# A change to a kernel

A Trainium2 kernel in raw Bass. Each change is traced through the code before it is run; then its result is given, and at the end why.

## The inputs

The reference program's inputs, by name, type and shape:

~~~text
L0_attn_x: float32 [2, 1024, 128]
L0_attn_in_proj_w: float32 [512, 128]
L0_attn_conv_w: float32 [256, 1, 4]
L0_attn_conv_b: float32 [256]
L0_attn_x_proj_w: float32 [96, 256]
L0_attn_dt_proj_w: float32 [256, 64]
L0_attn_dt_proj_b: float32 [256]
L0_attn_A_log: float32 [256, 16]
L0_attn_Dp: float32 [256]
L0_attn_out_proj_w: float32 [128, 256]
L0_ffn_weight: float32 [128, 128]
L0_ffn_bias: float32 [128]
L1_attn_A_log: float32 [16]
L1_attn_B: float32 [16, 128]
L1_attn_C: float32 [128, 16]
L1_attn_D: float32 [128]
L1_attn_W_delta: float32 [128, 128]
L1_attn_b_delta: float32 [128]
L1_ffn_Wr: float32 [128, 8]
L1_ffn_norm_w: float32 [8, 128]
L1_ffn_Wg: float32 [8, 128, 256]
L1_ffn_Wu: float32 [8, 128, 256]
L1_ffn_Wd: float32 [8, 256, 128]
L1_ffn_f_norm: float32 [128]
L1_ffn_fWg: float32 [128, 64]
L1_ffn_fWu: float32 [128, 64]
L1_ffn_fWd: float32 [64, 128]
~~~

## The kernel

This version passes the check below. Parts that the changes do not touch are left out, as marked.

~~~python
from contextlib import ExitStack
import concourse.bass as bass
from concourse import mybir
F32 = mybir.dt.float32
F32R = mybir.dt.float32r
F16 = mybir.dt.float16
BF16 = mybir.dt.bfloat16
F8 = mybir.dt.float8e4
U32 = mybir.dt.uint32
ALU = mybir.AluOpType
ACT = mybir.ActivationFunctionType
AX = mybir.AxisListType
P = 128
BATCH, LENGTH = 2, 1024
TOKENS = BATCH * LENGTH
CHUNK = 512
BLOCKS = CHUNK // P
CHUNKS = TOKENS // CHUNK
PER_BATCH = LENGTH // CHUNK
HALVES = 2
INNER = HALVES * P
STATE = 16
RANK = 64
TAPS = 4
EXPERTS = 8
# ... lines 26 to 28 left out
LN_EPS = 1e-5
RMS_EPS = 1e-6
RING = 3
STEPS = CHUNKS * STATE
# ... lines 33 to 38 stand in the diff
    "out_proj": HALVES * P, "ffn_w": P, "ffn_b": P, "l1_b": STATE, "l1_c": P, "l1_d": 1, "l1_delta": P,
    "l1_delta_b": 1, "l1_a_log": 1, "router": EXPERTS, "norm_w": EXPERTS, "f_norm": 1,
# ... lines 41 to 48 left out
class Marks:
    def __init__(self, sem, names):
        self.sem, self.names = sem, names.split()
        assert len(set(self.names)) == len(self.names)
    def done(self, c, name):
        return c * len(self.names) + self.names.index(name) + 1
def build(nc, x_t, params, w_gate, w_up, w_down, b_dram, weight_dram, out):
    with ExitStack() as ctx:
        def sb(name, shape, dt=F32):
            return ctx.enter_context(nc.sbuf_tensor(name, shape, dt))
        def bank(name):
            return ctx.enter_context(nc.psum_tensor(name, [P, 512], F32))
        def sem(name):
            return ctx.enter_context(nc.semaphore(name))
        par = sb("par", [P, PARAM_COLS])
        def par_of(name):
            a, w = AT[name]
            return par[:, a:a + w]
        ident = par_of("ident")
# ... lines 68 to 80 left out
        l1_rate = sb("l1_rate", [STATE, 1])
# ... lines 82 to 84 left out
        ffn_half = sb("ffn_half", [P, P], F8)
# ... lines 86 to 92 stand in the diff
        hidden = sb("hidden", [P, 2, 2, CHUNK])
        weight_row = sb("weight_row", [P, GROUP, CHUNK])
        acc_t = sb("acc_t", [P, CHUNK])
        x1 = sb("x1", [P, BLOCKS, P])
        acc = acc_t[:, :].rearrange("p (j d) -> p j d", j=BLOCKS)
        hn = x1
# ... lines 99 to 102 left out
        sp_relu = weight_row[:, 0:2, :]
        yg_t = hidden[:, 0, :, :]
        l1_ln = l1_abs = gelu[:, 0, 0, :]
        l1_exp = gelu[:, 0, 1, :]
        l1_relu = gelu[:, 1, 0, :]
        l1_sp = l1_t = gelu[:, 1, 1, :]
        l1_step, l1_decay = gelu[0:STATE, 2, 0, :], gelu[0:STATE, 2, 1, :]
# ... lines 110 to 115 left out
        sp_exp = sb("sp_exp", [P, HALVES, CHUNK])
        sp_ln = sp_abs
        delta = sb("delta", [P, 2, HALVES, CHUNK])
        du = sb("du", [P, 2, HALVES, CHUNK])
        y = sb("y", [P, 2, BLOCKS, INNER])
        b_row = sb("b_row", [P, 2, 2, CHUNK])
        decay = sb("decay", [P, RING, HALVES, CHUNK])
        drive = sb("drive", [P, RING, HALVES, CHUNK])
        state = sb("state", [P, 2, HALVES, CHUNK])
# ... lines 125 to 131 stand in the diff
        x1_q = sb("x1_q", [P, CHUNK], F8)
        ffn_out = sb("ffn_out", [P, BLOCKS, P], F16)
        r2 = x2 = x1_bias
        x2_t = sb("x2_t", [P, CHUNK])
        l1_state = sb("l1_state", [STATE, 2, CHUNK])
        mean_sq = sb("mean_sq", [P, BLOCKS])
        rms = sb("rms", [P, BLOCKS])
        rms_inv = sb("rms_inv", [P, BLOCKS])
        scale3 = sb("scale3", [P, BLOCKS])
        shift3 = sb("shift3", [P, BLOCKS])
        x3 = sb("x3", [P, BLOCKS, P])
# ... lines 143 to 147 left out
        exps = sb("exps", [P, BLOCKS, EXPERTS])
# ... lines 149 to 160 left out
        late = sb("late", [P, BLOCKS, EXPERTS])
        kept = sb("kept", [P, BLOCKS])
        weight0 = sb("weight0", [P, BLOCKS, EXPERTS])
        net_weight = sb("net_weight", [P, BLOCKS, NETS])
        weight, overflow = net_weight[:, :, 0:EXPERTS], net_weight[:, :, EXPERTS]
        weight_t = sb("weight_t", [NETS, CHUNK])
        weight_sum = sb("weight_sum", [P, BLOCKS])
# ... lines 168 to 174 stand in the diff
        ps_pre = bank("ps_pre")
        ps_h = [bank("ps_h0"), bank("ps_h1")]
        ps_g = [bank("ps_g0"), bank("ps_g1")]
        ps_u = [bank("ps_u0"), bank("ps_u1")]
        ps_acc = bank("ps_acc")
        loaded_first = sem("loaded_first")
        loaded_x = [sem(f"loaded_x{c}") for c in range(CHUNKS)]
# ... lines 182 to 185 left out
        stored = sem("stored")
        pool_const = sem("pool_const")
        setup_dve = Marks(sem("setup_dve"), "diag zero skip_diag rate ones clip small_a clip_half half_a "
                          "big small mask diff mix cast before l1_diag side_g side_u")
        setup_act = Marks(sem("setup_act"), "a_exp l1_exp conv0 conv1")
        setup_pe = Marks(sem("setup_pe"), "conv0 conv1")
        split_dve = sem("split_dve")
        pre_pe = Marks(sem("pre_pe"), "conv0 conv1 res0 res1 low crows dt0 dt1 skip0 skip1")
        pre_act = Marks(sem("pre_act"), "u0 u1 gate0 gate1 low crows abs0 relu0 abs1 relu1 exp0 exp1 ln0 ln1 y0 y1")
        pre_dve = Marks(sem("pre_dve"), "t0 a0 b0 t1 a1 b1 delta0 delta1 du0 du1")
        rows_out = sem("rows_out")
        rows_in = [sem(f"rows_in{i}") for i in range(2)]
        decay_act = sem("decay_act")
        drive_pool = sem("drive_pool")
        state_dve = sem("state_dve")
        carry_dve = sem("carry_dve")
# ... lines 202 to 211 stand in the diff
        gelu_act = sem("gelu_act")
        weighted_pool = sem("weighted_pool")
        up_pe = sem("up_pe")
# ... lines 215 to 223 stand in the diff
            return c // PER_BATCH, c % PER_BATCH * CHUNK
        def block_of(ap, j):
# ... lines 226 to 265 stand in the diff
            sp.dma_start(par[:, 0:FIRST_COLS], params[:, 0:FIRST_COLS]).then_inc(loaded_first, 16)
            for c in range(CHUNKS):
# ... lines 268 to 275 left out
            def pair(m):
                c, n = divmod(2 * m, STATE)
                if m >= 2:
                    sp.wait_ge(drive_pool, 2 * (m - 2) + 2)
# ... lines 280 to 283 left out
            def pre(c, k):
                if k == 2:
                    after(sp, pre_act, c, "low")
                    if c >= 2:
                        for i in range(2):
                            sp.wait_ge(rows_in[i], 16 * STATE // 4 * (c - 1))
                    sp.dma_start(b_dram[c % 2], low[RANK:RANK + STATE, c % 2, :]).then_inc(rows_out, 16)
            def step(c, n):
                g = c * STATE + n
                if g == 0:
                    pair(0)
# ... lines 295 to 301 stand in the diff
                    sp.dma_start(weight_dram[:, :], weight_t[:, :]).then_inc(weights_out, 16)
            def rows(c, i):
                if i == 0:
                    sp.wait_ge(weights_out, 16 * (c + 1))
                if c or i:
                    sp.wait_ge(weighted_pool, NETS * c + GROUP * i)
                elif i == 0:
                    after(sp, setup_pe, 0, "conv1")
# ... lines 310 to 315 stand in the diff
            run(pre=pre, step=step, tail=tail, rows=rows, fin=fin)
            sp.wait_ge(stored, 16 * CHUNKS)
        @block.tensor
        def _(pe):
            mm, turn = nc.tensor.matmul, nc.tensor.transpose
# ... lines 321 to 393 left out
            def tail(c, k):
                q = c % 2
                b, t0 = tokens(c)
                if k == 0:
                    after(pe, tail_dve, c, "yg")
                    if c:
                        pe.wait_ge(hidden_dve, NETS * c)
                        pe.wait_ge(gelu_act, NETS * c)
                    for h in range(HALVES):
# ... lines 403 to 409 stand in the diff
                        mm(block_of(ps_u[1][:, :], j), x_in[:, b, t:t + P], ident, start=True, stop=False)
# ... lines 411 to 423 left out
                if k == 4:
# ... lines 425 to 429 left out
                    mm(ps_u[0][:, :], par_of("l1_delta"), x2_t[:, :], start=True, stop=True).then_inc(tail_pe.sem, 1)
                    mm(ps_u[1][0:STATE, :], par_of("l1_b"), x2_t[:, :], start=True, stop=True).then_inc(tail_pe.sem, 1)
# ... lines 432 to 455 stand in the diff
                        mm(o, before[:, :], picked[:, j, :], start=True, stop=False)
                        for i in range(j):
# ... lines 458 to 466 stand in the diff
                    if released:
# ... lines 468 to 471 left out
                return last
# ... lines 473 to 480 stand in the diff
                        pe.wait_ge(loaded_down, 16)
                else:
                    pe.wait_ge(gelu_act, m)
                if e < EXPERTS:
                    layer_in(ps_g, "wg", e, None).then_inc(gate_pe, 1)
                else:
                    mm(ps_g[0][0:SIDE, :], side_g[:, :], hn_t[:, :], start=True, stop=True).then_inc(gate_pe, 1)
            def up(c, e):
                m = NETS * c + e
# ... lines 490 to 496 stand in the diff
                    mm(ps_u[0][0:SIDE, :], side_u[:, :], hn_t[:, :], start=True, stop=True).then_inc(up_pe, 1)
            def down(c, e):
# ... lines 499 to 505 left out
                else:
# ... lines 507 to 512 stand in the diff
                last.then_inc(fin_pe.sem, 1)
# ... lines 514 to 516 left out
        def _(act):
            def do(marks, out_, in_, func, **kw):
                nc.scalar.activation(out_, in_, func, **kw).then_inc(marks.sem, 1)
            def copy(marks, out_, in_, **kw):
# ... lines 521 to 526 stand in the diff
                for h in range(HALVES):
                    after(act, setup_pe, 0, f"conv{h}")
                    copy(setup_act, conv_proj[:, h, :, :], ps_h[h][:, :].rearrange("p (k d) -> p k d", k=TAPS))
            def pre(c, k):
                q = c % 2
                if k == 0:
                    for h in range(HALVES):
                        after(act, pre_pe, c, f"conv{h}")
                        if c and h == 0:
                            after(act, pre_dve, c - 1, "du1")
                            after(act, pre_pe, c - 1, "skip1")
                        do(pre_act, u[:, h, :], ps_pre[:, :], ACT.Silu, bias=conv_b[:, h:h + 1])
                if k == 1:
                    for g in range(2):
                        after(act, pre_pe, c, f"res{g}")
                        if c >= 2 and g == 0:
# ... lines 543 to 548 stand in the diff
                        act.wait_ge(rows_out, 16 * (c - 1))
                    copy(pre_act, low[:, q, :], ps_pre[0:RANK + STATE, :])
                if k == 3:
                    after(act, pre_pe, c, "crows")
                    if c >= 2:
                        act.wait_ge(y_dve, 2 * STATE * (c - 1))
                    copy(pre_act, c_rows[:, q, :, :], ps_pre[:, 0:BLOCKS * STATE].rearrange("p (j n) -> p j n", j=BLOCKS))
                if k == 4:
                    for h in range(HALVES):
                        after(act, pre_pe, c, f"dt{h}")
                        do(pre_act, sp_abs[:, h, :], ps_pre[:, :], ACT.Abs, bias=dt_b[:, h:h + 1])
                        if c and h == 0:
                            after(act, pre_dve, c - 1, "delta1")
                        do(pre_act, sp_relu[:, h, :], ps_pre[:, :], ACT.Relu, bias=dt_b[:, h:h + 1])
                    for h in range(HALVES):
                        after(act, pre_act, c, f"abs{h}")
                        do(pre_act, sp_exp[:, h, :], sp_abs[:, h, :], ACT.Exp, scale=-1.0)
                    for h in range(HALVES):
                        after(act, pre_act, c, f"exp{h}")
                        do(pre_act, sp_ln[:, h, :], sp_exp[:, h, :], ACT.Ln, bias=1.0)
                if k == 5:
                    for g in range(2):
                        after(act, pre_pe, c, f"skip{g}")
                        if c >= 2 and g == 0:
                            after(act, tail_pe, c - 2, "yg1")
                        copy(pre_act, y[:, q, 2 * g:2 * g + 2, :], ps_pre[:, :].rearrange("p (j d) -> p j d", j=2))
            def step(c, n):
# ... lines 576 to 582 left out
# ... lines 583 to 588 stand in the diff
                        act.wait_ge(down_pe, NETS * c)
                    for h in range(HALVES):
# ... lines 591 to 648 stand in the diff
                if m >= GROUP:
                    act.wait_ge(hidden_dve, m - GROUP + 1)
                if e < EXPERTS:
                    for f in range(2):
                        last = nc.scalar.activation(gelu[:, m % GROUP, f, :], ps_g[f][:, :], ACT.Gelu)
# ... lines 654 to 676 stand in the diff
                    after(pool, pre_dve, c, "du1")
# ... lines 678 to 680 left out
# ... lines 681 to 704 stand in the diff
                pool.wait_ge(weights_in, 16 * (m // GROUP + 1))
# ... lines 706 to 714 stand in the diff
            def do(marks, ins):
                ins.then_inc(marks.sem, 1)
            def own(marks, c, name):
                dve.wait_ge(marks.sem, marks.done(c, name))
# ... lines 719 to 751 left out
                do(setup_dve, v.tensor_copy(before[:, :], par_of("before")))
# ... lines 753 to 757 left out
            def split(e):
                norm = par_of("norm_w")[:, e:e + 1]
                for i, (kind, loaded) in enumerate((("wg", loaded_gate), ("wu", loaded_up))):
                    dve.wait_ge(loaded, 16)
                    high, low_part = (x[:, e, :] for x in w_in[kind])
                    v.tensor_scalar(high, w_loaded[kind][:, e, :], norm, None, ALU.mult).then_inc(split_dve, 1)
# ... lines 764 to 790 stand in the diff
                    after(dve, pre_act, c, "y1")
                else:
                    dve.wait_ge(y_dve, 2 * g)
                for i in range(2):
                    dve.wait_ge(turned_pe, 2 * g + i + 1)
                    for jj in range(2):
                        j = 2 * i + jj
                        last = v.scalar_tensor_tensor(y[:, c % 2, j, :], ps_h[i][:, jj * INNER:(jj + 1) * INNER],
                                                      c_rows[:, c % 2, j, n:n + 1], y[:, c % 2, j, :], ALU.mult, ALU.add)
                    last.then_inc(y_dve, 1)
            def step(c, n):
                g = c * STATE + n
                first = c % PER_BATCH == 0
                dve.wait_ge(drive_pool, g + 1)
                cc, nn = divmod(g - 2, STATE)
                if g >= 2 and cc % PER_BATCH == 0:
                    dve.wait_ge(carry_dve, (cc // PER_BATCH) * STATE + nn + 1)
                for h in range(HALVES):
                    dve.wait_ge(decay_act, 2 * g + h + 1)
                    if not first:
# ... lines 811 to 825 stand in the diff
                do(marks, last)
                own(marks, c, st)
# ... lines 828 to 836 stand in the diff
                q = c % 2
                if k == 0:
                    dve.wait_ge(y_dve, 2 * STATE * (c + 1))
                    do(tail_dve, v.tensor_tensor(y[:, q, :, :], y[:, q, :, :], res_gate[:, q, :, :], ALU.mult))
# ... lines 841 to 856 stand in the diff
                    own(tail_dve, c, "a")
# ... lines 858 to 864 stand in the diff
                    first = c % PER_BATCH == 0
# ... lines 866 to 887 stand in the diff
                    own(tail_dve, c, "lg")
# ... lines 889 to 894 stand in the diff
# ... lines 895 to 909 left out
                    for pick, i in ((pick1, 0), (pick2, 1)):
                        do(tail_dve, v.tensor_tensor(pick[:, :, :], index,
# ... lines 912 to 918 stand in the diff
                    do(tail_dve, v.scalar_tensor_tensor(late[:, :, :], counts, float(CAPACITY), picked[:, :, :],
# ... lines 920 to 936 left out
            def join(c, e):
# ... lines 938 to 940 left out
                if m >= 2:
                    dve.wait_ge(down_pe, m - 1)
                for f in range(2 if e < EXPERTS else 1):
                    w = P if e < EXPERTS else SIDE
# ... lines 945 to 967 stand in the diff
# ... lines 968 to 1019 left out
~~~

## The check

Each version is built for the chip and then run in the instruction-level simulator with its race detector on. The run must end, and the outputs must be finite and agree with the reference within bounds. A version can fail by a data race, a semaphore race, a deadlock, NaN or inf, wrong values, a read of memory that it has not written, or a refusal by the build. The simulator fills memory that was never written with NaN and refuses most reads of bytes that still belong to an earlier tile.

## Change 1, to the kernel above

~~~diff
--- before.py
+++ after.py
@@ -33,6 +33,7 @@
 LEAD = 2
 GROUP = 3
 NETS = EXPERTS + 1
+EXP_LN = "natural_log_exp_and_others"
 PARAMS = {
     "ident": P, "conv_w": HALVES * TAPS, "conv_b": HALVES, "dt_b": HALVES, "a_log": HALVES * STATE,
     "skip": HALVES, "in_x": HALVES * P, "in_res": INNER, "x_proj": HALVES * 96, "dt_proj": INNER,
@@ -86,7 +87,7 @@
         ffn_q = sb("ffn_q", [P, P], F16)
         before = sb("before", [P, P], BF16)
         ones = sb("ones", [P, P], BF16)
-        minus_half = sb("minus_half", [P, BLOCKS])
+        eps = sb("eps", [P, 2])
         side_g = sb("side_g", [P, SIDE])
         side_u = sb("side_u", [P, SIDE])
         gelu = sb("gelu", [P, GROUP, 2, CHUNK])
@@ -125,7 +126,7 @@
         carry = sb("carry", [P, HALVES, STATE])
         stats = sb("stats", [P, BLOCKS, 6])
         moments = sb("moments", [P, BLOCKS, 2])
-        var_eps = sb("var_eps", [P, BLOCKS])
+        var_log = sb("var_log", [P, BLOCKS])
         rstd = sb("rstd", [P, BLOCKS])
         shift = sb("shift", [P, BLOCKS])
         x1_bias = sb("x1_bias", [P, BLOCKS, P])
@@ -168,7 +169,7 @@
         x_weight = sb("x_weight", [P, BLOCKS])
         stats4 = sb("stats4", [P, BLOCKS, 6])
         moments4 = sb("moments4", [P, BLOCKS, 2])
-        var_eps4 = sb("var_eps4", [P, BLOCKS])
+        var_log4 = sb("var_log4", [P, BLOCKS])
         rstd4 = sb("rstd4", [P, BLOCKS])
         shift4 = sb("shift4", [P, BLOCKS])
         result = sb("result", [P, BLOCKS, P])
@@ -202,10 +203,11 @@
         turned_pe = sem("turned_pe")
         y_dve = sem("y_dve")
         tail_pe = Marks(sem("tail_pe"), "yg0 yg1 r1 x1t ffn x2t dlt bx mean r3 hnt logits counts wt")
-        tail_act = Marks(sem("tail_act"), "yg0 yg1 x1 x1q ffn x2 x2t abs relu exp ln step decay x3 hn hnt hi exps wt")
+        tail_act = Marks(sem("tail_act"), "yg0 yg1 l1 rstd1 x1 x1q ffn l2 rstd2 x2 x2t abs exp ln relu step decay "
+                         "l3 rstd3 l4 rms hn hnt hi x3 exps wt")
         tail_dve = Marks(sem("tail_dve"), "yg st1 mo1 sh1 r2 st2 mo2 sh2 t a b sp drive scan st3 mo3 vr msq sh3 inv s3 "
                          "f3 lo lg top cen tot tinv probs sort where wf p1 p2 picked late over kept w0 w wsum xw red psum pbef")
-        tail_pool = Marks(sem("tail_pool"), "v1 rstd1 bias v2 rstd2 v3 rstd3 v4 rms")
+        tail_pool = Marks(sem("tail_pool"), "bias")
         weights_out = sem("weights_out")
         weights_in = sem("weights_in")
         gate_pe = sem("gate_pe")
@@ -215,9 +217,8 @@
         hidden_dve = sem("hidden_dve")
         down_pe = sem("down_pe")
         fin_pe = Marks(sem("fin_pe"), "acc")
-        fin_act = Marks(sem("fin_act"), "acc_t result")
+        fin_act = Marks(sem("fin_act"), "acc_t l rstd result")
         fin_dve = Marks(sem("fin_dve"), "acc st mo sh")
-        fin_pool = Marks(sem("fin_pool"), "v rstd")
         def after(eng, marks, c, name):
             eng.wait_ge(marks.sem, marks.done(c, name))
         def tokens(c):
@@ -226,40 +227,45 @@
             return ap[:, j * P:(j + 1) * P]
         def blocks_of(ap):
             return ap.rearrange("p (j d) -> p j d", j=BLOCKS)
-        PRE_PARTS, TAIL_PARTS = 6, 9
-        SLOTS = [("pre", k, k) for k in range(PRE_PARTS)]
-        SLOTS += [("tail", k, 16 + t) for k, t in enumerate((0, 1, 2, 2, 3, 4, 5, 6, 6))]
-        for i in range(NETS // GROUP):
-            at = 16 + 6 + 3 * i
+        PRE, DELTA, DU = (0, 1, 2, 3, 5, 7), 6.5, 8
+        TAIL = (0.5, 2, 2.5, 3.5, 4, 5.5, 6, 6.5, 7, 7, 8, 8.5, 8.5)
+        GATE, UP, JOIN, DOWN = (8.5, 11, 13), (0.5, 1, 1.5), 0.5, 1
+        SLOTS = [("pre", k, at) for k, at in enumerate(PRE)] + [("delta", 0, DELTA), ("du", 0, DU)]
+        SLOTS += [("tail", k, STATE + at) for k, at in enumerate(TAIL)]
+        for i, at in enumerate(GATE):
+            at += STATE
             SLOTS += [("rows", i, at - (i > 0))]
-            SLOTS += [("gate", GROUP * i + e, at) for e in range(GROUP)]
-            SLOTS += [("up", GROUP * i + e, at + e) for e in range(GROUP)]
-            SLOTS += [("join", GROUP * i + e, at + e + 1) for e in range(GROUP)]
-            SLOTS += [("down", GROUP * i + e, at + e + 2) for e in range(GROUP)]
-        SLOTS += [("fin", 0, 33)]
-        LAST = 16 * CHUNKS + 18
+            for e in range(GROUP):
+                net, up_at = GROUP * i + e, at + UP[e]
+                SLOTS += [("gate", net, at), ("up", net, up_at), ("join", net, up_at + JOIN), ("down", net, up_at + DOWN)]
+        FIN = (0, 0.5, 1)
+        SLOTS += [("fin", k, 2 * STATE + at) for k, at in enumerate(FIN)]
+        SLOTS = sorted(((kind, k, int(2 * at)) for kind, k, at in SLOTS), key=lambda x: -x[2])
+        HALF_STEPS = 2 * STEPS + max(at for _, _, at in SLOTS) - 2 * STATE + 1
         def run(lead=0, **parts):
-            for k in range(PRE_PARTS):
-                if "pre" in parts:
-                    parts["pre"](0, k)
+            def part(kind, c, k):
+                if kind in parts:
+                    parts[kind](c, k)
+            for kind, k, at in sorted(SLOTS, key=lambda x: x[2]):
+                if at < 2 * STATE and kind in ("pre", "delta", "du"):
+                    part(kind, 0, k)
             for g in range(lead):
-                parts["step"](*divmod(g, STATE))
-            for slot in range(LAST):
-                if "step" in parts and slot + lead < STEPS:
-                    parts["step"](*divmod(slot + lead, STATE))
-                if slot == STEPS and "flush" in parts:
-                    parts["flush"](CHUNKS - 1, 0)
-                for kind, k, at in sorted(SLOTS, key=lambda x: -x[2]):
-                    if at < STATE:
-                        c = slot // STATE + 1 if slot % STATE == at else -1
-                        if not 0 < c < CHUNKS:
-                            continue
-                    elif (slot - at) % STATE == 0 and 0 <= (slot - at) // STATE < CHUNKS:
-                        c = (slot - at) // STATE
-                    else:
-                        continue
-                    if kind in parts:
-                        parts[kind](c, k)
+                part("step", *divmod(g, STATE))
+            for half in range(HALF_STEPS):
+                g = half // 2
+                if half % 2 == 0 and g + lead < STEPS:
+                    part("step", *divmod(g + lead, STATE))
+                if half % 2 and g <= STEPS:
+                    part("finish", *divmod(g, STATE))
+                for kind, k, at in SLOTS:
+                    if kind in ("pre", "delta", "du"):
+                        c = (half - at) // (2 * STATE) + 1
+                        if (half - at) % (2 * STATE) == 0 and 0 < c < CHUNKS:
+                            part(kind, c, k)
+                    elif (half - at) % (2 * STATE) == 0:
+                        c = (half - at) // (2 * STATE)
+                        if 0 <= c < CHUNKS:
+                            part(kind, c, k)
         block = ctx.enter_context(nc.Block())
         @block.sync
         def _(sp):
@@ -295,7 +301,7 @@
                 if g % 2 == 0 and g + 2 < STEPS:
                     pair(g // 2 + 1)
             def tail(c, k):
-                if k == 8:
+                if k == 12:
                     after(sp, tail_act, c, "wt")
                     if c:
                         sp.wait_ge(weights_in, 16 * (NETS // GROUP) * c)
@@ -310,6 +316,8 @@
                 sp.dma_start(weight_row[:, :, :], weight_dram[None, GROUP * i:GROUP * (i + 1), :]
                              .broadcast_to([P, GROUP, CHUNK])).then_inc(weights_in, 16)
             def fin(c, k):
+                if k < 2:
+                    return
                 after(sp, fin_act, c, "result")
                 sp.dma_start(out[c * CHUNK:(c + 1) * CHUNK, :].rearrange("(j t) d -> t j d", j=BLOCKS),
                              result[:, :, :]).then_inc(stored, 16)
@@ -403,7 +411,6 @@
                         for j in range(BLOCKS):
                             last = turn(block_of((ps_g[0], ps_u[0])[h][:, :], j), y[:, q, j, h * P:(h + 1) * P], ident)
                         last.then_inc(tail_pe.sem, 1)
-                if k == 1:
                     after(pe, tail_act, c, "yg1")
                     for j in range(BLOCKS):
                         t = TAPS - 1 + t0 + j * P
@@ -432,24 +439,24 @@
                 if k == 5:
                     after(pe, tail_dve, c, "sp")
                     mm(ps_g[1][0:STATE, :], mean_w[:, :], l1_sp[:, :], start=True, stop=True).then_inc(tail_pe.sem, 1)
+                if k == 6:
                     after(pe, tail_dve, c, "scan")
                     for j in range(BLOCKS):
                         mm(block_of(ps_g[0][:, :], j), x2_t[:, j * P:(j + 1) * P], l1_diag[:, :], start=True, stop=False)
                         last = mm(block_of(ps_g[0][:, :], j), l1_state[:, q, j * P:(j + 1) * P],
                                   par_of("l1_c")[0:STATE, :], start=False, stop=True)
                     last.then_inc(tail_pe.sem, 1)
-                if k == 6:
+                if k == 9:
                     after(pe, tail_act, c, "hn")
                     for j in range(BLOCKS):
                         last = turn(block_of(ps_u[0][:, :], j), hn[:, j, :], ident)
                     last.then_inc(tail_pe.sem, 1)
-                if k == 7:
                     after(pe, tail_act, c, "hnt")
                     for j in range(BLOCKS):
                         last = mm(ps_g[1][:, j * EXPERTS:(j + 1) * EXPERTS], hn_t[:, j * P:(j + 1) * P],
                                   par_of("router"), start=True, stop=True)
                     last.then_inc(tail_pe.sem, 1)
-                if k == 8:
+                if k == 11:
                     after(pe, tail_dve, c, "picked")
                     for j in range(BLOCKS):
                         o = ps_u[1][:, j * EXPERTS:(j + 1) * EXPERTS]
@@ -458,9 +465,10 @@
                             mm(o, ones[:, :], picked[:, i, :], start=False, stop=False)
                         last = mm(o, ones[:, :], picked_before[:, :], start=False, stop=True)
                     last.then_inc(tail_pe.sem, 1)
+                if k == 12:
                     after(pe, tail_dve, c, "w")
                     for j in range(BLOCKS):
-                        last = mm(ps_g[1][0:NETS, j * P:(j + 1) * P], net_weight[:, j, :], ident, start=True, stop=True)
+                        last = mm(ps_u[1][0:NETS, j * P:(j + 1) * P], net_weight[:, j, :], ident, start=True, stop=True)
                     last.then_inc(tail_pe.sem, 1)
             def layer_in(banks, kind, e, released):
                 for f in range(2):
@@ -473,8 +481,8 @@
             def gate(c, e):
                 m = NETS * c + e
                 if e == 0:
-                    after(pe, tail_dve, c, "lo")
-                    after(pe, tail_act, c, "wt")
+                    after(pe, tail_dve, c, "lg")
+                    after(pe, tail_act, c, "x3")
                     if c == 0:
                         pe.wait_ge(split_dve, 4 * EXPERTS)
                         after(pe, setup_dve, 0, "side_u")
@@ -490,7 +498,7 @@
                 if e:
                     pe.wait_ge(hidden_dve, m)
                 else:
-                    after(pe, tail_dve, c, "late")
+                    after(pe, tail_act, c, "wt")
                 if e < EXPERTS:
                     layer_in(ps_u, "wu", e, None).then_inc(up_pe, 1)
                 else:
@@ -507,6 +515,8 @@
                     last = mm(ps_acc[:, :], par_of("side_d")[0:SIDE, :], hidden[0:SIDE, m % 2, 0, :], start=False, stop=True)
                 last.then_inc(down_pe, 1)
             def fin(c, k):
+                if k:
+                    return
                 after(pe, fin_act, c, "acc_t")
                 for j in range(BLOCKS):
                     last = turn(block_of(ps_acc[:, :], j), acc_t[:, j * P:(j + 1) * P], ident)
@@ -521,6 +531,7 @@
                 nc.scalar.copy(out_, in_, **kw).then_inc(marks.sem, 1)
             def setup():
                 act.wait_ge(loaded_first, 16)
+                act.wait_ge(pool_const, 3)
                 do(setup_act, decay_rate[:, :, :], par_of("a_log").rearrange("p (h n) -> p h n", h=HALVES), ACT.Exp)
                 act.wait_ge(loaded_rest, 16)
                 do(setup_act, l1_rate[:, :], par_of("l1_a_log")[0:STATE, :], ACT.Exp)
@@ -543,6 +554,7 @@
                             after(act, tail_dve, c - 2, "yg")
                         do(pre_act, res_gate[:, q, 2 * g:2 * g + 2, :],
                            ps_pre[:, :].rearrange("p (j d) -> p j d", j=2), ACT.Silu)
+                    nc.scalar.preload_act_table_set(EXP_LN)
                 if k == 2:
                     after(act, pre_pe, c, "low")
                     if c >= 2:
@@ -583,6 +595,15 @@
                 for h in range(HALVES):
                     nc.scalar.activation(decay[:, g % RING, h, :], delta[:, c % 2, h, :], ACT.Exp,
                                          scale=decay_rate[:, h, n:n + 1]).then_inc(decay_act, 1)
+            def rsqrt(marks, c, log, log_name, in_, eps_, out_):
+                do(marks, log, in_, ACT.Ln, bias=eps_)
+                after(act, marks, c, log_name)
+                do(marks, out_, log, ACT.Exp, scale=-0.5)
+            def normalise(marks, out_, of, scales, shifts):
+                for j in range(BLOCKS):
+                    last = nc.scalar.activation(out_[:, j, :], of(j), ACT.Identity,
+                                                bias=shifts[:, j:j + 1], scale=scales[:, j:j + 1])
+                last.then_inc(marks.sem, 1)
             def tail(c, k):
                 if k == 0:
                     if c:
@@ -591,58 +612,55 @@
                         after(act, tail_pe, c, f"yg{h}")
                         copy(tail_act, yg_t[:, h, :], (ps_g[0], ps_u[0])[h][:, :])
                 if k == 1:
+                    after(act, tail_dve, c, "mo1")
+                    rsqrt(tail_act, c, var_log[:, :], "l1", moments[:, :, 1], eps[:, 0:1], rstd[:, :])
+                if k == 2:
                     after(act, tail_dve, c, "sh1")
-                    for j in range(BLOCKS):
-                        last = nc.scalar.activation(x1[:, j, :], block_of(ps_u[1][:, :], j), ACT.Identity,
-                                                    bias=shift[:, j:j + 1], scale=rstd[:, j:j + 1])
-                    last.then_inc(tail_act.sem, 1)
-                if k == 2:
+                    normalise(tail_act, x1, lambda j: block_of(ps_u[1][:, :], j), rstd, shift)
                     after(act, tail_pe, c, "x1t")
                     copy(tail_act, x1_q[:, :], ps_g[1][:, :], saturate=False)
                     after(act, tail_pe, c, "ffn")
                     copy(tail_act, ffn_out[:, :, :], blocks_of(ps_u[0][:, :]))
                 if k == 3:
+                    after(act, tail_dve, c, "mo2")
+                    rsqrt(tail_act, c, var_log[:, :], "l2", moments[:, :, 1], eps[:, 0:1], rstd[:, :])
+                if k == 4:
                     after(act, tail_dve, c, "sh2")
-                    for j in range(BLOCKS):
-                        last = nc.scalar.activation(x2[:, j, :], r2[:, j, :], ACT.Identity,
-                                                    bias=shift[:, j:j + 1], scale=rstd[:, j:j + 1])
-                    last.then_inc(tail_act.sem, 1)
-                if k == 4:
+                    normalise(tail_act, x2, lambda j: r2[:, j, :], rstd, shift)
                     after(act, tail_pe, c, "x2t")
                     copy(tail_act, x2_t[:, :], ps_g[0][:, :])
                     after(act, tail_pe, c, "dlt")
-                    do(tail_act, l1_abs[:, :], ps_u[0][:, :], ACT.Abs, bias=par_of("l1_delta_b"))
-                    do(tail_act, l1_relu[:, :], ps_u[0][:, :], ACT.Relu, bias=par_of("l1_delta_b"))
+                    do(tail_act, l1_abs, ps_u[0][:, :], ACT.Abs, bias=par_of("l1_delta_b"))
                     after(act, tail_act, c, "abs")
-                    do(tail_act, l1_exp[:, :], l1_abs[:, :], ACT.Exp, scale=-1.0)
+                    do(tail_act, l1_exp, l1_abs, ACT.Exp, scale=-1.0)
                     after(act, tail_act, c, "exp")
-                    do(tail_act, l1_ln[:, :], l1_exp[:, :], ACT.Ln, bias=1.0)
+                    do(tail_act, l1_ln, l1_exp, ACT.Ln, bias=1.0)
+                    do(tail_act, l1_relu, ps_u[0][:, :], ACT.Relu, bias=par_of("l1_delta_b"))
                 if k == 5:
                     after(act, tail_pe, c, "mean")
-                    copy(tail_act, l1_step[:, :], ps_g[1][0:STATE, :])
-                    do(tail_act, l1_decay[:, :], ps_g[1][0:STATE, :], ACT.Exp, scale=l1_rate[:, :])
-                if k == 6:
-                    after(act, tail_dve, c, "sh3")
-                    for j in range(BLOCKS):
-                        last = nc.scalar.activation(x3[:, j, :], block_of(ps_g[0][:, :], j), ACT.Identity,
-                                                    bias=shift[:, j:j + 1], scale=rstd[:, j:j + 1])
-                    last.then_inc(tail_act.sem, 1)
+                    copy(tail_act, l1_step, ps_g[1][0:STATE, :])
+                    do(tail_act, l1_decay, ps_g[1][0:STATE, :], ACT.Exp, scale=l1_rate[:, :])
+                if k == 7:
+                    after(act, tail_dve, c, "mo3")
+                    rsqrt(tail_act, c, var_log[:, :], "l3", moments[:, :, 1], eps[:, 0:1], rstd[:, :])
+                if k == 8:
+                    after(act, tail_dve, c, "msq")
+                    rsqrt(tail_act, c, var_log[:, :], "l4", mean_sq[:, :], eps[:, 1:2], rms[:, :])
+                if k == 9:
                     after(act, tail_dve, c, "f3")
-                    for j in range(BLOCKS):
-                        last = nc.scalar.activation(hn[:, j, :], block_of(ps_g[0][:, :], j), ACT.Identity,
-                                                    bias=shift3[:, j:j + 1], scale=scale3[:, j:j + 1])
-                    last.then_inc(tail_act.sem, 1)
+                    normalise(tail_act, hn, lambda j: block_of(ps_g[0][:, :], j), scale3, shift3)
                     after(act, tail_pe, c, "hnt")
                     copy(tail_act, hn_t[:, :], ps_u[0][:, :])
                     copy(tail_act, hn_parts[0][:, :], ps_u[0][:, :])
-                if k == 7:
+                    normalise(tail_act, x3, lambda j: block_of(ps_g[0][:, :], j), rstd, shift)
+                if k == 10:
                     after(act, tail_dve, c, "cen")
                     do(tail_act, exps[:, :, :], centred[:, :, :], ACT.Exp)
-                if k == 8:
+                if k == 12:
                     after(act, tail_pe, c, "wt")
                     if c:
                         act.wait_ge(weights_out, 16 * c)
-                    copy(tail_act, weight_t[:, :], ps_g[1][0:NETS, :])
+                    copy(tail_act, weight_t[:, :], ps_u[1][0:NETS, :])
             def gate(c, e):
                 m = NETS * c + e
                 act.wait_ge(gate_pe, m + 1)
@@ -654,23 +672,27 @@
                 else:
                     last = nc.scalar.activation(gelu[0:SIDE, m % GROUP, 0, :], ps_g[0][0:SIDE, :], ACT.Gelu)
                 last.then_inc(gelu_act, 1)
+                if e % GROUP == GROUP - 1:
+                    nc.scalar.preload_act_table_set(EXP_LN)
             def fin(c, k):
-                act.wait_ge(down_pe, NETS * (c + 1))
-                copy(fin_act, acc_t[:, :], ps_acc[:, :])
-                after(act, fin_dve, c, "sh")
-                if c:
-                    act.wait_ge(stored, 16 * c)
-                for j in range(BLOCKS):
-                    last = nc.scalar.activation(result[:, j, :], acc[:, j, :], ACT.Identity,
-                                                bias=shift4[:, j:j + 1], scale=rstd4[:, j:j + 1])
-                last.then_inc(fin_act.sem, 1)
+                if k == 0:
+                    act.wait_ge(down_pe, NETS * (c + 1))
+                    copy(fin_act, acc_t[:, :], ps_acc[:, :])
+                if k == 1:
+                    after(act, fin_dve, c, "mo")
+                    rsqrt(fin_act, c, var_log4[:, :], "l", moments4[:, :, 1], eps[:, 0:1], rstd4[:, :])
+                if k == 2:
+                    after(act, fin_dve, c, "sh")
+                    if c:
+                        act.wait_ge(stored, 16 * c)
+                    normalise(fin_act, result, lambda j: acc[:, j, :], rstd4, shift4)
             setup()
             run(lead=LEAD, pre=pre, step=step, tail=tail, gate=gate, fin=fin)
         @block.gpsimd
         def _(pool):
-            nc.gpsimd.memset(minus_half[:, :], -0.5).then_inc(pool_const, 1)
+            nc.gpsimd.memset(eps[:, 0:1], LN_EPS).then_inc(pool_const, 1)
             nc.gpsimd.memset(mean_w[:, :], 1.0 / P).then_inc(pool_const, 1)
-            pool.wait_ge(pool_const, 2)
+            nc.gpsimd.memset(eps[:, 1:2], RMS_EPS).then_inc(pool_const, 1)
             def step(c, n):
                 g = c * STATE + n
                 if n == 0:
@@ -681,24 +703,12 @@
                 nc.gpsimd.tensor_tensor(drive[:, g % RING, :, :], du[:, c % 2, :, :],
                                         b_row[:, g // 2 % 2, n % 2:n % 2 + 1, :].broadcast_to([P, HALVES, CHUNK]),
                                         ALU.mult).then_inc(drive_pool, 1)
-            def rsqrt(marks, c, v, in_, eps, in_name, in_marks, out_, scratch):
-                after(pool, in_marks, c, in_name)
-                nc.gpsimd.tensor_scalar(scratch[:, :], in_, 1.0, eps, ALU.mult, ALU.add).then_inc(marks.sem, 1)
-                after(pool, marks, c, v)
-                nc.gpsimd.tensor_tensor(out_, scratch[:, :], minus_half[:, :], ALU.pow).then_inc(marks.sem, 1)
             def tail(c, k):
-                if k == 1:
-                    rsqrt(tail_pool, c, "v1", moments[:, :, 1], LN_EPS, "mo1", tail_dve, rstd[:, :], var_eps)
                 if k == 2:
                     after(pool, tail_act, c, "x1")
                     nc.gpsimd.tensor_tensor(x1_bias[:, :, :], x1[:, :, :],
                                             par_of("ffn_b")[:, None, :].broadcast_to([P, BLOCKS, P]),
                                             ALU.add).then_inc(tail_pool.sem, 1)
-                if k == 3:
-                    rsqrt(tail_pool, c, "v2", moments[:, :, 1], LN_EPS, "mo2", tail_dve, rstd[:, :], var_eps)
-                if k == 6:
-                    rsqrt(tail_pool, c, "v3", moments[:, :, 1], LN_EPS, "mo3", tail_dve, rstd[:, :], var_eps)
-                    rsqrt(tail_pool, c, "v4", mean_sq[:, :], RMS_EPS, "msq", tail_dve, rms[:, :], var_eps)
             def gate(c, e):
                 m = NETS * c + e
                 pool.wait_ge(gelu_act, m + 1)
@@ -706,9 +716,7 @@
                 part = gelu[:, m % GROUP, :, :] if e < EXPERTS else gelu[0:SIDE, m % GROUP, 0:1, :]
                 row = weight_row[0:part.shape[0], m % GROUP:m % GROUP + 1, :]
                 nc.gpsimd.tensor_tensor(part, part, row.broadcast_to(list(part.shape)), ALU.mult).then_inc(weighted_pool, 1)
-            def fin(c, k):
-                rsqrt(fin_pool, c, "v", moments4[:, :, 1], LN_EPS, "mo", fin_dve, rstd4[:, :], var_eps4)
-            run(step=step, tail=tail, up=gate, fin=fin)
+            run(step=step, tail=tail, up=gate)
         @block.vector
         def _(dve):
             v = nc.vector
@@ -764,27 +772,27 @@
                     dve.wait_ge(split_dve, 4 * e + 2 * i + 1)
                     v.scalar_tensor_tensor(low_part, w_loaded[kind][:, e, :], norm, high, ALU.mult,
                                            ALU.subtract).then_inc(split_dve, 1)
-            def pre(c, k):
+            def make_delta(c, k):
                 q = c % 2
-                if k == 4:
-                    after(dve, pre_act, c, "ln1")
-                    if c >= 2:
-                        dve.wait_ge(decay_act, 2 * STATE * (c - 1))
-                    for h in range(HALVES):
-                        do(pre_dve, v.tensor_scalar(delta[:, q, h, :], sp_exp[:, h, :], 1.0, -1.0, ALU.add, ALU.add))
-                        own(pre_dve, c, f"t{h}")
-                        do(pre_dve, v.tensor_tensor(delta[:, q, h, :], sp_ln[:, h, :], delta[:, q, h, :], ALU.subtract))
-                        own(pre_dve, c, f"a{h}")
-                        do(pre_dve, v.tensor_tensor(delta[:, q, h, :], delta[:, q, h, :], sp_exp[:, h, :], ALU.add))
-                    for h in range(HALVES):
-                        own(pre_dve, c, f"b{h}")
-                        do(pre_dve, v.tensor_tensor(delta[:, q, h, :], delta[:, q, h, :], sp_relu[:, h, :], ALU.add))
-                if k == 5:
-                    if c >= 2:
-                        dve.wait_ge(drive_pool, STATE * (c - 1))
-                    for h in range(HALVES):
-                        own(pre_dve, c, f"delta{h}")
-                        do(pre_dve, v.tensor_tensor(du[:, q, h, :], delta[:, q, h, :], u[:, h, :], ALU.mult))
+                after(dve, pre_act, c, "ln1")
+                if c >= 2:
+                    dve.wait_ge(decay_act, 2 * STATE * (c - 1))
+                for h in range(HALVES):
+                    do(pre_dve, v.tensor_scalar(delta[:, q, h, :], sp_exp[:, h, :], 1.0, -1.0, ALU.add, ALU.add))
+                    own(pre_dve, c, f"t{h}")
+                    do(pre_dve, v.tensor_tensor(delta[:, q, h, :], sp_ln[:, h, :], delta[:, q, h, :], ALU.subtract))
+                    own(pre_dve, c, f"a{h}")
+                    do(pre_dve, v.tensor_tensor(delta[:, q, h, :], delta[:, q, h, :], sp_exp[:, h, :], ALU.add))
+                for h in range(HALVES):
+                    own(pre_dve, c, f"b{h}")
+                    do(pre_dve, v.tensor_tensor(delta[:, q, h, :], delta[:, q, h, :], sp_relu[:, h, :], ALU.add))
+            def make_du(c, k):
+                q = c % 2
+                if c >= 2:
+                    dve.wait_ge(drive_pool, STATE * (c - 1))
+                for h in range(HALVES):
+                    own(pre_dve, c, f"delta{h}")
+                    do(pre_dve, v.tensor_tensor(du[:, q, h, :], delta[:, q, h, :], u[:, h, :], ALU.mult))
             def add_y(g):
                 c, n = divmod(g, STATE)
                 if n == 0:
@@ -811,15 +819,15 @@
                         dve.wait_ge(carry_dve, (c // PER_BATCH) * STATE + n + 1)
                     v.tensor_tensor_scan(state[:, g % 2, h, :], decay[:, g % RING, h, :], drive[:, g % RING, h, :],
                                          0.0 if first else carry[:, h, n:n + 1], ALU.mult, ALU.add).then_inc(state_dve, 1)
+            def finish(c, n):
+                g = c * STATE + n
                 if g:
                     add_y(g - 1)
                 if c == 0 and n % 2 == 0:
                     split(n // 2)
-                if first:
+                if c < CHUNKS and c % PER_BATCH == 0:
                     dve.wait_ge(state_dve, 2 * g + 2)
                     v.tensor_copy(carry[:, :, n:n + 1], state[:, g % 2, :, CHUNK - 1:CHUNK]).then_inc(carry_dve, 1)
-            def flush(c, k):
-                add_y(STEPS - 1)
             def layer_norm_stats(marks, c, of, st, mo):
                 for j in range(BLOCKS):
                     last = v.bn_stats(stats[:, j, :], of(j))
@@ -828,9 +836,9 @@
                 for j in range(BLOCKS):
                     last = v.bn_aggr(moments[:, j, :], stats[:, j, :])
                 do(marks, last)
-            def layer_norm_shift(marks, pool_marks, c, r, sh):
-                after(dve, pool_marks, c, r)
-                do(marks, v.scalar_tensor_tensor(shift[:, :], moments[:, :, 0], -1.0, rstd[:, :], ALU.mult, ALU.mult))
+            def layer_norm_shift(marks, act_marks, c, r, means, scales, shifts):
+                after(dve, act_marks, c, r)
+                do(marks, v.scalar_tensor_tensor(shifts[:, :], means, -1.0, scales[:, :], ALU.mult, ALU.mult))
             def each(ap):
                 return ap[:, :, None].broadcast_to([P, BLOCKS, EXPERTS])
             def tail(c, k):
@@ -841,16 +849,18 @@
                 if k == 1:
                     after(dve, tail_pe, c, "r1")
                     layer_norm_stats(tail_dve, c, lambda j: block_of(ps_u[1][:, :], j), "st1", "mo1")
-                    layer_norm_shift(tail_dve, tail_pool, c, "rstd1", "sh1")
+                if k == 2:
+                    layer_norm_shift(tail_dve, tail_act, c, "rstd1", moments[:, :, 0], rstd, shift)
                 if k == 3:
                     after(dve, tail_act, c, "ffn")
                     after(dve, tail_pool, c, "bias")
                     do(tail_dve, v.tensor_tensor(r2[:, :, :], ffn_out[:, :, :], x1_bias[:, :, :], ALU.add))
                     own(tail_dve, c, "r2")
                     layer_norm_stats(tail_dve, c, lambda j: r2[:, j, :], "st2", "mo2")
-                    layer_norm_shift(tail_dve, tail_pool, c, "rstd2", "sh2")
                 if k == 4:
-                    after(dve, tail_act, c, "ln")
+                    layer_norm_shift(tail_dve, tail_act, c, "rstd2", moments[:, :, 0], rstd, shift)
+                if k == 5:
+                    after(dve, tail_act, c, "relu")
                     do(tail_dve, v.tensor_scalar(l1_t[:, :], l1_exp[:, :], 1.0, -1.0, ALU.add, ALU.add))
                     own(tail_dve, c, "t")
                     do(tail_dve, v.tensor_tensor(l1_t[:, :], l1_ln[:, :], l1_t[:, :], ALU.subtract))
@@ -858,7 +868,7 @@
                     do(tail_dve, v.tensor_tensor(l1_t[:, :], l1_t[:, :], l1_exp[:, :], ALU.add))
                     own(tail_dve, c, "b")
                     do(tail_dve, v.tensor_tensor(l1_sp[:, :], l1_t[:, :], l1_relu[:, :], ALU.add))
-                if k == 5:
+                if k == 6:
                     after(dve, tail_act, c, "decay")
                     do(tail_dve, v.tensor_tensor(l1_drive[:, :], l1_step[:, :], ps_u[1][0:STATE, :], ALU.mult))
                     own(tail_dve, c, "drive")
@@ -866,22 +876,24 @@
                     do(tail_dve, v.tensor_tensor_scan(l1_state[:, q, :], l1_decay[:, :], l1_drive[:, :],
                                                       0.0 if first else l1_state[:, 1 - q, CHUNK - 1:CHUNK],
                                                       ALU.mult, ALU.add))
-                if k == 6:
+                if k == 7:
                     after(dve, tail_pe, c, "r3")
                     layer_norm_stats(tail_dve, c, lambda j: block_of(ps_g[0][:, :], j), "st3", "mo3")
-                    after(dve, tail_pool, c, "rstd3")
+                if k == 8:
+                    after(dve, tail_act, c, "rstd3")
                     do(tail_dve, v.tensor_tensor(mean_sq[:, :], moments[:, :, 1], rstd[:, :], ALU.mult))
                     own(tail_dve, c, "vr")
                     do(tail_dve, v.tensor_tensor(mean_sq[:, :], mean_sq[:, :], rstd[:, :], ALU.mult))
                     do(tail_dve, v.scalar_tensor_tensor(shift[:, :], moments[:, :, 0], -1.0, rstd[:, :], ALU.mult, ALU.mult))
-                    after(dve, tail_pool, c, "rms")
+                if k == 9:
+                    after(dve, tail_act, c, "rms")
                     own(tail_dve, c, "sh3")
                     do(tail_dve, v.scalar_tensor_tensor(rms_inv[:, :], mean_sq[:, :], RMS_EPS, rms[:, :], ALU.add, ALU.mult))
                     do(tail_dve, v.tensor_tensor(scale3[:, :], rstd[:, :], rms[:, :], ALU.mult))
                     do(tail_dve, v.tensor_tensor(shift3[:, :], shift[:, :], rms[:, :], ALU.mult))
+                if k == 10:
                     after(dve, tail_act, c, "hi")
                     do(tail_dve, v.tensor_tensor(hn_parts[1][:, :], ps_u[0][:, :], hn_parts[0][:, :], ALU.subtract))
-                if k == 7:
                     after(dve, tail_pe, c, "logits")
                     do(tail_dve, v.tensor_tensor(logits[:, :, :], ps_g[1][:, 0:BLOCKS * EXPERTS].rearrange(
                         "p (j e) -> p j e", j=BLOCKS), each(rms_inv), ALU.mult))
@@ -889,6 +901,7 @@
                     do(tail_dve, v.tensor_reduce(top[:, :], logits[:, :, :], AX.X, ALU.max))
                     own(tail_dve, c, "top")
                     do(tail_dve, v.tensor_tensor(centred[:, :, :], logits[:, :, :], each(top), ALU.subtract))
+                if k == 11:
                     after(dve, tail_act, c, "exps")
                     do(tail_dve, v.tensor_reduce(total[:, :], exps[:, :, :], AX.X, ALU.add))
                     own(tail_dve, c, "tot")
@@ -912,7 +925,7 @@
                                                      where_f[:, :, i:i + 1].broadcast_to([P, BLOCKS, EXPERTS]), ALU.is_equal))
                     own(tail_dve, c, "p2")
                     do(tail_dve, v.tensor_tensor(picked[:, :, :], pick1[:, :, :], pick2[:, :, :], ALU.add))
-                if k == 8:
+                if k == 12:
                     after(dve, tail_pe, c, "counts")
                     own(tail_dve, c, "picked")
                     counts = ps_u[1][:, 0:BLOCKS * EXPERTS].rearrange("p (j e) -> p j e", j=BLOCKS)
@@ -945,23 +958,24 @@
                     last = v.tensor_tensor(hidden[0:w, m % 2, f, :], gelu[0:w, m % GROUP, f, :], ps_u[f][0:w, :], ALU.mult)
                 last.then_inc(hidden_dve, 1)
             def fin(c, k):
-                after(dve, fin_pe, c, "acc")
-                for j in range(BLOCKS):
-                    last = v.scalar_tensor_tensor(acc[:, j, :], x3[:, j, :], x_weight[:, j:j + 1],
-                                                  block_of(ps_acc[:, :], j), ALU.mult, ALU.add)
-                do(fin_dve, last)
-                own(fin_dve, c, "acc")
-                for j in range(BLOCKS):
-                    last = v.bn_stats(stats4[:, j, :], acc[:, j, :])
-                do(fin_dve, last)
-                own(fin_dve, c, "st")
-                for j in range(BLOCKS):
-                    last = v.bn_aggr(moments4[:, j, :], stats4[:, j, :])
-                do(fin_dve, last)
-                after(dve, fin_pool, c, "rstd")
-                do(fin_dve, v.scalar_tensor_tensor(shift4[:, :], moments4[:, :, 0], -1.0, rstd4[:, :], ALU.mult, ALU.mult))
+                if k == 1:
+                    after(dve, fin_pe, c, "acc")
+                    for j in range(BLOCKS):
+                        last = v.scalar_tensor_tensor(acc[:, j, :], x3[:, j, :], x_weight[:, j:j + 1],
+                                                      block_of(ps_acc[:, :], j), ALU.mult, ALU.add)
+                    do(fin_dve, last)
+                    own(fin_dve, c, "acc")
+                    for j in range(BLOCKS):
+                        last = v.bn_stats(stats4[:, j, :], acc[:, j, :])
+                    do(fin_dve, last)
+                    own(fin_dve, c, "st")
+                    for j in range(BLOCKS):
+                        last = v.bn_aggr(moments4[:, j, :], stats4[:, j, :])
+                    do(fin_dve, last)
+                if k == 2:
+                    layer_norm_shift(fin_dve, fin_act, c, "rstd", moments4[:, :, 0], rstd4, shift4)
             setup()
-            run(pre=pre, step=step, tail=tail, join=join, fin=fin, flush=flush)
+            run(delta=make_delta, du=make_du, step=step, finish=finish, tail=tail, join=join, fin=fin)
 def kernel(**inputs):
     import numpy as np
     import concourse.bacc as bacc
~~~

### Trace

1. Hunks in order.
   - Names: `EXP_LN` is added. `minus_half` [P,4] becomes `eps` [P,2], and `var_eps`/`var_eps4` become `var_log`/`var_log4`.
   - Marks: `tail_act` is reordered and gains `l1`–`l4`, the `rstd` marks and `rms`. `tail_pool` shrinks to `bias`. `fin_act` gains `l rstd`, and `fin_pool` goes.
   - `run`: half-step slots, new `delta`, `du` and `finish` parts, no `flush`.
   - sync: the weight store moves to tail 12, and the output store runs only at fin 2.
   - tensor: tail parts are renumbered, `wt` moves from `ps_g[1]` to `ps_u[1]`, and gate and up waits change.
   - scalar: `rsqrt` by Ln and Exp, `normalise`, table preloads, and fin in three parts.
   - gpsimd: the pow code leaves, and three memsets remain.
   - vector: `make_delta`, `make_du`, `finish`, and split tail and fin parts.

2. Do the marks match issue order? ACT issues yg0 yg1; l1 rstd1; x1 x1q ffn; l2 rstd2; x2 x2t abs exp ln relu; step decay; l3 rstd3; l4 rms; hn hnt hi x3; exps; wt. That is the string exactly. `fin_act` gives acc_t, l, rstd, result. DVE order is still st1 mo1 sh1 … vr msq sh3 inv s3 f3 lo lg. PE still gives yg0 yg1 r1 … logits counts wt. Every `done` index holds.

3. Loop bounds. The largest `at` is 2*33 = 66, so `HALF_STEPS` = 128+66-32+1 = 163. Chunk 3's fin 2 falls at half 96+66 = 162, which is included. `finish` at half 129 has g = 64 and runs `add_y(63)`. The guard `c < CHUNKS` stops a carry write there. The prologue takes pre, delta and du for chunk 0 in time order, and half = at gives c = 1, so nothing runs twice.

4. State reuse. `add_y(g-1)` runs in finish g (half 2g+1) and waits `turned_pe` for g-1. Scan g+1 overwrites `state[(g-1)%2]` at half 2g+2, later on the same queue. The carry copy is fenced by `dve.wait_ge(state_dve, 2 * g + 2)`, and scan g+2 waits `carry_dve`. For n = 0, `add_y` waits `y1`, produced at slot 7 of the previous period.

5. Does delaying `add_y` deadlock? The PE step body is left out. The conservative supposition is that transposes for g need `add_y(g-1)`, so PE slots at half 2g clear only after DVE finish at 2g+1. A cycle then needs a DVE part on an even half that waits on PE work of that same half.
   - Tail 1 at 2 needs r1, from PE at 0.5.
   - Tail 4 at 4 needs rstd2, from ACT at 3.5.
   - Tail 6 at 6 needs decay, from ACT and PE at 5.5.
   - Tail 8 at 7 needs rstd3, from 6.5.
   - Tail 9 at 7 needs rms, from ACT at 7, which needs only msq from DVE tail 8.
   - Tail 10 at 8 needs hi and logits, from 7. Had these stayed in part 9, that would be the cycle; the split avoids it.
   - Fin 2 at 33 needs rstd, from 32.5.

   Odd-half parts run after `finish`: tail 7 at 6.5 needs r3 from PE at 6, and fin 1 at 32.5 needs acc from PE at 32. Both are free.

6. Expert pipeline. Group 0 gates sit at 24.5, ups at 25, 25.5, 26, joins half a step later, and downs at 26, 26.5, 27. Join 1 at 26 needs up 1 at 25.5. Join 2 at 26.5 needs up 2 and down 0, both at 26. Join 5 at 29 needs up 5 at 28.5 and down 3 at 28.5. ACT gate 8 at 29 needs `hidden_dve` 6, which is join 5 at 29; that join does not wait for gate 8. Join 8 at 31 needs up 8 and down 6, both at 30.5. In half 52 the stable sort puts PE down 0 before up 2; up 2 waits for join 1, which waits only for earlier work.

7. sync. `rows(c,2)` at 28 waits `weighted_pool` 9c+6, from Pool at 28.5. Pool's step 28 needs pair 14, issued by sync at step 26. So sync blocks without starving Pool. `rows(c,1)` at 26 needs Pool's up 2 at 26, whose pair is already out.

8. ACT lead. Scan 31 needs decay 31, issued at ACT half 58 before that half's gates. Those gates need PE half 58, freed by DVE finish 29 at half 59, which precedes scan 31. No loop.

9. PSUM. `wt` now overwrites counts in `ps_u[1]`. PE waits `w`, which comes after `late`, the printed reader of counts. ACT copies `ps_u[1]`, and `up` waits `wt` before writing the bank. Gate no longer waits wt, but wt no longer uses `ps_g`. It waits `lg`, the last read of the logits in `ps_g[1]`, and `x3`, the last read of `ps_g[0]`. `ps_u[0]` is read by `lo`; up's wait on wt implies w, hence lo. While x3 reads `ps_g[0]`, DVE reads `ps_u[0]` and `ps_g[1]`: different banks, as the Trainium skill's PSUM page demands between engines.

10. Small tiles. `var_log` is rewritten by l2 after mo2, long after rstd1 completed, since sh1 waited for rstd1. l4 writes it after msq, whose DVE path waited rstd3. `rstd` is overwritten by rstd2 after mo2, which follows sh1 and, through DVE's wait for `ffn`, x1 on ACT. `moments` is rewritten at mo2 only after DVE waited `ffn`, which follows l1's read. x3 reads `rstd` and `shift` after f3, so sh3 is complete; next-chunk writers come after x3. `lg` reads `rms_inv`: logits implies hnt, hn and f3, which is after inv. Ln to Exp carries its own completion wait, which the same-engine pipeline needs.

11. Does relocated relu or delta collide with aliases? `l1_relu` is `gelu[:,1,0]`, distinct from ln's and exp's places, and DVE now waits `relu`. `sp_relu` lies in `weight_row`: delta(c+2) at 6.5 reads it, du(c+2) at 8 waits delta1, and `rows(c,0)` needs wt, which follows w on DVE at 8.5. The earlier write at 5 follows ACT's fin 0 wait on all downs of the previous chunk. `sp_abs` has its allocation on a left-out line; u's wait on `du1` covers its chunk-to-chunk reuse.

12. Constants. ACT waits `pool_const` 3, the total, so both `eps` columns exist before any Ln. No other waiter on this semaphore is printed; `mean_w` remains the second memset. Bias `eps[:, 0:1]` is a [P,1] fp32 operand, and `moments[:, :, 1]` matches [P,4]. The pow waits leave together with their instructions.

13. Numbers. exp(-0.5·ln(v+eps)) is the inverse root, with var about or above zero, so Ln sees a positive input. The ScalarE page gives exp errors up to 165 ULP, around 1e-5 relative: small, though fp8 rounding and routing could amplify it. The set named in `EXP_LN` holds both functions. How `preload_act_table_set` treats later Silu and Gelu is not something the Trainium skill says.

14. Weighing. No cycle, unordered access or missing mark was found. The riskiest new access is `wt` in `ps_u[1]` over counts; it is closed by `after(pe, tail_dve, c, "w")` before and `after(pe, tail_act, c, "wt")` in `up`. Residual risk lies in the unseen PE step and the preload call. The forecast is a pass.

Verdict before the run: it passes the check (chance of passing: 82 in 100).

### Result

The version passed the check.

## Why change 1 passed

A near version deadlocked:

~~~text
DeadlockException: Deadlock detected!
simulate(): machine quiescent with 53 timeline(s) still parked — deadlock:
  core 0 I-118: parked on SemWait { wait: SyncWait { sync_type: semaphore, id: 140, ant_name: Some("fin_act"), wait_mode: sem_ge_imm, wait_value: Some(4), wait_reg: None }, receive_overhead_ns: 0 }
  core 0 I-2327: parked on SemWait { wait: SyncWait { sync_type: semaphore, id: 138, ant_name: Some("down_pe"), wait_mode: sem_ge_imm, wait_value: Some(9), wait_reg: None }, receive_overhead_ns: 4 }
[cut]
~~~

From that version to this one:

~~~diff
--- before.py
+++ after.py
@@ -230,5 +230,5 @@
         PRE, DELTA, DU = (0, 1, 2, 3, 5, 7), 6.5, 8
         TAIL = (0.5, 2, 2.5, 3.5, 4, 5.5, 6, 6.5, 7, 7, 8, 8.5, 8.5)
-        GATE = (8.5, 11, 13.5)
+        GATE, UP, JOIN, DOWN = (8.5, 11, 13), (0.5, 1, 1.5), 0.5, 1
         SLOTS = [("pre", k, at) for k, at in enumerate(PRE)] + [("delta", 0, DELTA), ("du", 0, DU)]
         SLOTS += [("tail", k, STATE + at) for k, at in enumerate(TAIL)]
@@ -237,7 +237,8 @@
             SLOTS += [("rows", i, at - (i > 0))]
             for e in range(GROUP):
-                net, up_at = GROUP * i + e, at + 0.5 + e * 0.8
-                SLOTS += [("gate", net, at), ("up", net, up_at), ("join", net, up_at + 1), ("down", net, up_at + 1.5)]
-        SLOTS += [("fin", 0, 2 * STATE + 1), ("fin", 1, 2 * STATE + 1.5), ("fin", 2, 2 * STATE + 2)]
+                net, up_at = GROUP * i + e, at + UP[e]
+                SLOTS += [("gate", net, at), ("up", net, up_at), ("join", net, up_at + JOIN), ("down", net, up_at + DOWN)]
+        FIN = (0, 0.5, 1)
+        SLOTS += [("fin", k, 2 * STATE + at) for k, at in enumerate(FIN)]
         SLOTS = sorted(((kind, k, int(2 * at)) for kind, k, at in SLOTS), key=lambda x: -x[2])
         HALF_STEPS = 2 * STEPS + max(at for _, _, at in SLOTS) - 2 * STATE + 1
@@ -262,5 +263,5 @@
                         if (half - at) % (2 * STATE) == 0 and 0 < c < CHUNKS:
                             part(kind, c, k)
-                    elif (half - at) % (2 * STATE) == 0 and 0 <= (half - at) // (2 * STATE) + 1 - 0 <= CHUNKS:
+                    elif (half - at) % (2 * STATE) == 0:
                         c = (half - at) // (2 * STATE)
                         if 0 <= c < CHUNKS:
~~~

The riskiest place is the turn of the chunk. PE `tail(c, 0)` now also holds `after(pe, tail_act, c, "yg1")`. ACT's `tail(c, 0)` first runs `act.wait_ge(down_pe, NETS * c)`. So PE must issue down 8 of chunk 0 before `tail(1, 0)`, which stands at 32.5, half 65. `GATE, UP, JOIN, DOWN = (8.5, 11, 13), (0.5, 1, 1.5), 0.5, 1` does that: gate 29, up 8 at 30.5, down 8 at 31.5, half 63.

In the near version gate is at 29.5 and up 8 at 29.5 + 0.5 + 1.6 = 31.6. Down 8 is then at 33.1, half 66, behind `tail(1, 0)`. PE waits for `yg1`, ACT for `down_pe` 9, and PE's ninth increment stands behind its own wait. The message shows a wait for `down_pe` at 9, likely ACT's in `tail(1, 0)`, since `fin(0, 0)` comes only at half 66. The wait for `fin_act` at 4 is sync's store of chunk 0, a consequence. The rule, from the code and each queue's program order, is that a wait may not precede on its own queue the increment it indirectly needs. The `c` range condition selects the same chunks in both versions.

The trace in hindsight. The forecast was right, but the deciding check is missing. Step 5 says "A cycle then needs a DVE part on an even half"; the near version's cycle joins PE and ACT, at PE half 65 against down 8 at half 66. Steps 5 and 6 never place down 8 (31.5, half 63) against the next chunk's `tail(1, 0)` (half 65). Step 6's other slots, step 3's 163 half-steps, step 7's pairs and step 8's decay order recount correctly. Step 5 supposed the left-out PE step body. Step 11 left `sp_abs` partly to an unseen line, and step 13 left the preload's effect open. The pass settles these for the simulator; on a chip they are not run.

To carry over. When parts are re-slotted or merged in a software pipeline, place the previous chunk's last increment (here down 8) against the next chunk's first wait on every queue, including waits through a second engine. Fractional slots should be recomputed after `int(2 * at)`.
